# A change to a kernel

A Trainium2 kernel in Tile for eight cores. Each change is traced through the code before it is run; then its result is given, and at the end why.

## The inputs

From the reference program:

~~~python
kernel_name = 'mk_adj_ffn_d1_adj_r2_f63699'
~~~

The reference program's inputs, by name, type and shape, before any split over the cores:

~~~text
x: bfloat16 [16, 512, 128]
adj: bfloat16 [16, 512, 512]
L0_gnn_Wq: bfloat16 [128, 128]
L0_gnn_Wk: bfloat16 [128, 128]
L0_gnn_Wv: bfloat16 [128, 128]
L0_gnn_Wo: bfloat16 [128, 128]
L0_gnn_bo: bfloat16 [128]
L0_ffn_router_w: bfloat16 [8, 128]
L0_ffn_w1: bfloat16 [8, 341, 128]
L0_ffn_w2: bfloat16 [8, 128, 341]
L0_ffn_w3: bfloat16 [8, 341, 128]
~~~

## The kernel

This version passes the check below. Lines that stand in the diff are not repeated here, as marked.

~~~python
from concourse import mybir
from concourse.libnrt import PhysicalAddress, get_dma_mask_from_physical, logical_to_physical_core_id
from concourse.masks import make_identity
BF = mybir.dt.bfloat16
F32 = mybir.dt.float32
U32 = mybir.dt.uint32
ALU = mybir.AluOpType
ACT = mybir.ActivationFunctionType
AX = mybir.AxisListType
SH = ("core_a", "core_b", "hbm")
GROUPS = [list(range(8))]
H = 341
KT = [(0, 128), (128, 128), (256, 85)]
W3O = 342
W2O = 684
SIG = 2.0**-59
LSIG = 40.8956838
WC = 1068
def input_shard_spec():
    return {
        "x": (SH, None, None),
        "adj": (SH, None, None),
        "L0_ffn_w1": (SH, None, None),
        "L0_ffn_w2": (SH, None, None),
        "L0_ffn_w3": (SH, None, None),
    }
def kernel(tc, ins, outs):
    nc = tc.nc
    x, adj, out = ins["x"], ins["adj"], outs[0]
    V, S, G, PE, SP = nc.vector, nc.scalar, nc.gpsimd, nc.tensor, nc.sync
    ET = mybir.EngineType
# ... lines 32 to 38 stand in the diff
        x_sb = cp.tile([128, 2, 4, 128], BF, name="x_sb")
        wn = cp.tile([128, 4, 128], BF, name="wn")
        rw = cp.tile([8, 128], BF, name="rw")
        bo_b = cp.tile([128, 128], BF, name="bo_b")
        adj_sb = cp.tile([128, 2, 4, 512], BF, name="adj_sb")
        w13 = cp.tile([128, 2, 3, 128], BF, name="w13")
        w2n = cp.tile([128, H], BF, name="w2n")
        warm = cp.tile([128, 1], F32, name="warm")
        ident = cp.tile([128, 128], BF, name="ident")
        identf = cp.tile([128, 128], F32, name="identf")
        mhalf = cp.tile([128, 4], F32, name="mhalf")
        eps6 = cp.tile([128, 1], F32, name="eps6")
        epsl = cp.tile([128, 1], F32, name="epsl")
        sel4 = cp.tile([128, 4], BF, name="sel4")
        krow = cp.tile([128, 1], F32, name="krow")
        iota8i = cp.tile([128, 8], mybir.dt.int32, name="iota8i")
        iota8 = cp.tile([128, 8], F32, name="iota8")
        wqT = cp.tile([128, 2, 4, 32], BF, name="wqT")
        wkT = cp.tile([128, 2, 4, 32], BF, name="wkT")
        wvT = cp.tile([128, 128], BF, name="wvT")
        wo_pad = cp.tile([128, 2, 4, 32], BF, name="wo_pad")
        woT = cp.tile([128, 2, 128], BF, name="woT")
        rwT = cp.tile([128, 8], F32, name="rwT")
        wown = cp.tile([128, WC], BF, name="wown")
        wall = cp.tile([128, 8, WC], BF, name="wall")
        qT = cp.tile([128, 2, 2, 512], BF, name="qT")
        kT = cp.tile([128, 2, 2, 512], BF, name="kT")
        vp = cp.tile([128, 2, 4, 8, 32], BF, name="vp")
        adjT = cp.tile([128, 2, 4, 512], BF, name="adjT")
        nmT = cp.tile([128, 2, 512], BF, name="nmT")
        x2 = cp.tile([128, 2, 4, 128], F32, name="x2")
        xb = cp.tile([128, 2, 4, 128], F32, name="xb")
        xn2T = cp.tile([128, 2, 512], BF, name="xn2T")
        gd = nc.dram_tensor("gd", [2, 8, 4, 128], BF)
        gb = cp.tile([128, 2, 4096], BF, name="gb")
        gates = cp.tile([128, 2, 4, 8], BF, name="gates")
        ys = cp.tile([128, 2, 512], BF, name="ys")
        every = cp.tile([128, 2, 8, 512], BF, name="every")
        V.memset(warm[:], 0.0)
        S.dma_start(out=wn[:, 0], in_=ins["L0_gnn_Wq"][:, :])
        SP.dma_start(out=x_sb[:, 0], in_=x[0].rearrange("(p t) c -> p t c", t=4))
        SP.dma_start(out=wn[:, 1], in_=ins["L0_gnn_Wk"][:, :])
        SP.dma_start(out=adj_sb[:, 0], in_=adj[0].rearrange("(p t) k -> p t k", t=4))
        S.activation(warm[:], warm[:], ACT.Exp)
        SP.dma_start(out=wn[:, 2], in_=ins["L0_gnn_Wv"][:, :])
        SP.dma_start(out=x_sb[:, 1], in_=x[1].rearrange("(p t) c -> p t c", t=4))
        SP.dma_start(out=adj_sb[:, 1], in_=adj[1].rearrange("(p t) k -> p t k", t=4))
        for i, n in enumerate(["w1", "w3"]):
            w = ins["L0_ffn_" + n]
            SP.dma_start(out=w13[:, i, 0:2], in_=w[0, 0:256].rearrange("(k p) c -> p k c", p=128))
            SP.dma_start(out=w13[0:85, i, 2], in_=w[0, 256:341])
        SP.dma_start(out=w2n[:], in_=ins["L0_ffn_w2"][0])
        SP.dma_start(out=wn[:, 3], in_=ins["L0_gnn_Wo"][:, :])
        SP.dma_start(out=rw[:], in_=ins["L0_ffn_router_w"][:, :])
        SP.dma_start(
            out=bo_b[:], in_=ins["L0_gnn_bo"][:].rearrange("(o c) -> o c", o=1).to_broadcast([128, 128])
        )
        make_identity(nc, ident[:])
        G.memset(mhalf[:], -0.5)
        G.memset(eps6[:], 1e-6)
        G.memset(epsl[:], 1e-6 * SIG)
        V.memset(wqT[:], 0.0)
# ... lines 101 to 112 stand in the diff
            G.memset(wown[:, 341:342], 0.0)
            G.memset(wown[:, 683:684], 0.0)
# ... lines 115 to 123 stand in the diff
                PE.transpose(pw[:, i * 128 : i * 128 + 128], wn[:, i], ident[:])
            S.activation(
                wqT[:, :, :, 0:16], pw[:, 0:128].rearrange("p (g h d) -> p g h d", g=2, d=16), ACT.Copy, scale=0.25
            )
            S.copy(wkT[:, :, :, 0:16], pw[:, 128:256].rearrange("p (g h d) -> p g h d", g=2, d=16))
        def prep_v():
            pw = psb(BF, "pwv")
            PE.transpose(pw[:, 0:128], wn[:, 2], ident[:])
            S.copy(wvT[:], pw[:, 0:128])
        def prep_w13():
            pw2 = psb(BF, "pw2")
            for i in range(2):
                for k, (o, n) in enumerate(KT):
                    PE.transpose(pw2[:, i * 342 + o : i * 342 + o + n], w13[0:n, i, k], ident[0:n, 0:n])
            V.tensor_copy(
                wown[:, 0:684].rearrange("p (a n) -> p a n", a=2)[:, :, 0:341],
                pw2[:, 0:684].rearrange("p (a n) -> p a n", a=2)[:, :, 0:341],
            )
        def prep_w2():
            pw3 = psb(BF, "pw3")
            for k, (o, n) in enumerate(KT):
                PE.transpose(pw3[0:n, k * 128 : k * 128 + 128], w2n[:, o : o + n], ident[:])
            V.tensor_copy(wown[:, W2O : W2O + 256], pw3[:, 0:256])
            V.tensor_copy(wown[0:85, W2O + 256 : W2O + 384], pw3[0:85, 256:384])
        def prep_wo():
            V.tensor_copy(wo_pad[:, :, :, 0:16], wn[:, 3].rearrange("p (g h d) -> p g h d", g=2, d=16))
            pw4 = psb(BF, "pw4")
            for g in range(2):
                PE.transpose(
                    pw4[:, g * 128 : g * 128 + 128], wo_pad[:, g].rearrange("p h d -> p (h d)"), ident[:]
                )
            PE.transpose(pw4[:, 256:264], rw[:], ident[0:8, 0:8])
            V.tensor_copy(woT[:], pw4[:, 0:256].rearrange("p (g c) -> p g c", g=2))
            V.tensor_copy(rwT[:], pw4[:, 256:264])
        def ln_stats(src, tag):
            st = wp.tile([128, 4, 6], F32, name="st" + tag, tag="st")
            mv = wp.tile([128, 4, 2], F32, name="mv" + tag, tag="mv")
            rs = wp.tile([128, 4], F32, name="rs" + tag, tag="rs")
            for t in range(4):
                V.bn_stats(st[:, t], src[:, t])
            for t in range(4):
# ... lines 165 to 171 stand in the diff
                V.tensor_scalar(xn[:, t], src[:, t], mv[:, t, 0:1], rs[:, t : t + 1], ALU.subtract, ALU.mult)
        xnT = {}
        def ln1(b):
            xnT[b] = wp.tile([128, 512], BF, name="xnT", tag="xnT", bufs=2)
            xn = wp.tile([128, 4, 128], BF, name="xn", tag="xn", bufs=2)
            mv, rs = ln_stats(x_sb[:, b], "a%d" % b)
            ln_rstd(mv, rs)
            return xn, mv, rs
# ... lines 180 to 198 stand in the diff
                PE.matmul(
                    p[:, t * 128 : t * 128 + 128], xnT[b][:, t * 128 : t * 128 + 128], wvT[:], start=(t == 0), stop=(t == 3)
                )
            V.tensor_copy(vp[:, b, :, :, 0:16], p[:, 0:512].rearrange("p (t h d) -> p t h d", t=4, d=16))
        def adj_prep(b, half, eng):
            p = psb(BF, "padj")
            for kk in range(2):
                kt = half * 2 + kk
                for qt in range(4):
                    PE.transpose(
                        p[:, (kk * 4 + qt) * 128 : (kk * 4 + qt) * 128 + 128],
                        adj_sb[:, b, qt].rearrange("p (k t) -> p t k", t=4)[:, kt],
                        ident[:],
                    )
            d = adjT[:, b, half * 2 : half * 2 + 2].rearrange("p a q -> p (a q)")
            if eng is S:
                S.activation(d, p[:, 0:1024], ACT.Identity, bias=epsl[:], scale=SIG)
            else:
                V.tensor_scalar(d, p[:, 0:1024], 1e-6, SIG, ALU.add, ALU.mult)
        gr = {}
        def gram():
            pg = gr[0] = psb(F32, "pgram")
            for i, w in enumerate((wqT, wkT)):
                for g in range(2):
                    m = w[:, g].rearrange("p h d -> p (h d)")
                    PE.matmul(
                        pg[:, (i * 2 + g) * 128 : (i * 2 + g) * 128 + 128], m, m, start=(i + g == 0), stop=(i + g == 2)
                    )
# ... lines 227 to 233 stand in the diff
                    pg[h * 32 : h * 32 + 32, 0:512].rearrange("p (a n) -> p a n", a=4)[:, :, h * 32 : h * 32 + 32],
                    AX.X,
                    ALU.add,
# ... lines 237 to 257 stand in the diff
                    q_, k_ = qT[:, :, 0], kT[:, :, 0]
                else:
                    mv, rs = ln_stats(x_sb[:, 1], "f")
                    V.tensor_scalar(rs[:], mv[:, :, 1], 1e-5, None, ALU.add)
                    S.activation(rs[:], rs[:], ACT.Sqrt)
                    V.reciprocal(rs[:], rs[:])
                    xn = wp.tile([128, 4, 128], BF, name="xnm", tag="xn", bufs=2)
                    ln_apply(x_sb[:, 1], xn, mv, rs)
                    pt = psb(BF, "ptm")
                    for t in range(4):
                        PE.transpose(pt[:, t * 128 : t * 128 + 128], xn[:, t], ident[:])
                    xm = wp.tile([128, 512], BF, name="xm", tag="xm", bufs=1)
# ... lines 270 to 285 stand in the diff
                for t in range(4):
                    la = wp.tile([128, 512], F32, name="la", tag="la", bufs=2)
                    S.activation(la[:], adj_sb[:, b, t], ACT.Ln, bias=eps6[:])
                    mx = wp.tile([128, 8], F32, name="mx", tag="mx", bufs=2)
                    for g in range(2):
                        for h in range(4):
                            p = psb(F32, "psm")
                            PE.matmul(
                                p[:, 0:512],
                                q_[h * 32 : h * 32 + 32, g, t * 128 : t * 128 + 128],
                                k_[h * 32 : h * 32 + 32, g],
                                start=True,
                                stop=True,
                            )
                            sm = wp.tile([128, 512], F32, name="sm", tag="sm", bufs=2)
                            V.tensor_tensor(
                                sm[:].rearrange("q (t p) -> q t p", t=4),
                                p[:, 0:512].rearrange("q (t p) -> q t p", t=4),
                                la[:].rearrange("q (p t) -> q t p", t=4),
                                ALU.add,
                            )
                            V.tensor_reduce(mx[:, g * 4 + h : g * 4 + h + 1], sm[:], AX.X, ALU.max)
                    V.tensor_scalar(
                        nmn[:, t, :, :, 16], mx[:].rearrange("p (g h) -> p g h", g=2), -1.0, LSIG, ALU.mult, ALU.add
                    )
                for g in range(2):
                    p = psb(BF, "pnm")
                    for t in range(4):
                        PE.transpose(
                            p[:, t * 128 : t * 128 + 128], nmn[:, t, g].rearrange("p h j -> p (h j)"), ident[:]
                        )
                    if b == 0:
                        V.tensor_tensor(qT[:, g, 0], qT[:, g, 0], p[:, 0:512], ALU.add)
                    else:
                        V.tensor_copy(nmT[:, g], p[:, 0:512])
            S.activation(warm[:], warm[:], ACT.Exp)
        oT = {}
        po = {}
        sp_ = {}
        pr_ = {}
        UN = [(b, g, kt, hp) for b in range(2) for g in range(2) for kt in range(4) for hp in range(2)]
        def smat(i):
# ... lines 328 to 334 stand in the diff
                    p[:, hh * 512 : hh * 512 + 512],
                    kT[h * 32 : h * 32 + 32, g, b, kt * 128 : kt * 128 + 128],
                    qT[h * 32 : h * 32 + 32, g, b],
                    start=True,
                    stop=True,
                )
            sp_[i] = p
# ... lines 342 to 349 stand in the diff
                pr_[i // 2][:, hp * 2 : hp * 2 + 2],
                ex[:],
                adjT[:, b, kt : kt + 1].to_broadcast([128, 2, 512]),
                ALU.mult,
            )
        def pv(j):
            if j < 0:
                return
            b, g, kt, _ = UN[2 * j]
            if kt == 0:
                po[b, g] = pa.tile([128, 512], F32, name="po", tag="acc")
            pr = pr_.pop(j)
            for h in range(4):
                PE.matmul(
                    po[b, g][h * 32 : h * 32 + 32, :],
                    vp[:, b, kt, g * 4 + h],
                    pr[:, h],
                    start=(kt == 0),
# ... lines 368 to 376 stand in the diff
                    pd[:, t * 4 : t * 4 + 4], ob[:, t * 128 : t * 128 + 128], sel4[:], start=(t == 0), stop=(t == 3)
                )
            rf = wp.tile([128, 16], F32, name="rf", tag="rf")
# ... lines 380 to 395 stand in the diff
            G.tensor_tensor(
                xb[:, b], x_sb[:, b], bo_b[:].rearrange("p (o c) -> p o c", o=1).to_broadcast([128, 4, 128]), ALU.add
            )
        def post_a(b):
            p = psb(F32, "pwo")
            n = 0
            for t in range(4):
                for g in range(2):
                    PE.matmul(
                        p[:, t * 128 : t * 128 + 128],
                        oT[b, g][:, t * 128 : t * 128 + 128],
                        woT[:, g],
                        start=(n == 0),
                        stop=(n == 7),
# ... lines 410 to 427 stand in the diff
            pl = psb(F32, "pl")
            for t in range(4):
                PE.matmul(
                    pl[:, t * 8 : t * 8 + 8], xfT[:, t * 128 : t * 128 + 128], rwT[:], start=(t == 0), stop=(t == 3)
                )
            T = lambda n: wp.tile([128, 4, 8], F32, name=n, tag=n, bufs=2)
# ... lines 434 to 449 stand in the diff
            V.tensor_scalar(er[:], et[:], -1.0, 1.0, ALU.mult, ALU.add)
            V.reciprocal(er[:], er[:])
            V.scalar_tensor_tensor(ee[:], et[:], 1.0, er[:], ALU.add, ALU.mult)
            zz = wp.tile([128, 4], F32, name="zz", tag="zz", bufs=2)
            V.tensor_reduce(zz[:], ee[:], AX.X, ALU.add)
            V.tensor_tensor(m1[:], m1[:], ee[:], ALU.mult)
            z2 = wp.tile([128, 4], F32, name="z2", tag="z2", bufs=2)
            V.tensor_reduce(z2[:], m1[:], AX.X, ALU.add)
            V.scalar_tensor_tensor(z2[:], zz[:], 1e-9, z2[:], ALU.mult, ALU.add)
            V.reciprocal(z2[:], z2[:])
# ... lines 460 to 469 stand in the diff
                out=gb[:, b],
                in_=gd[b : b + 1].rearrange("o e t p -> o (e t p)").to_broadcast([128, 4096]),
            )
        py = {}
        FT = [(b, e, k) for b in range(2) for e in range(8) for k in range(3)]
        xg_ = {}
        ph_ = {}
        hh_ = {}
        def xgate(b, e, eng):
# ... lines 479 to 501 stand in the diff
            o, n = KT[k]
            if e == 0 and k == 0:
                py[b] = pa.tile([128, 512], F32, name="py", tag="acc")
            hh = hh_.pop(i)
            for t in range(4):
                PE.matmul(
                    py[b][:, t * 128 : t * 128 + 128],
                    hh[0:n, t * 128 : t * 128 + 128],
                    wall[0:n, e, W2O + k * 128 : W2O + k * 128 + 128],
# ... lines 511 to 624 stand in the diff
                b, e, k = FT[i]
# ... lines 626 to 642 stand in the diff
~~~

## The check

Each version is built for the chip and then run in the instruction-level simulator with its race detector on. The run must end, and the outputs must be finite and agree with the reference within bounds. A version can fail by a data race, a semaphore race, a deadlock, NaN or inf, wrong values, a read of memory that it has not written, or a refusal by the build. The simulator fills memory that was never written with NaN and refuses most reads of bytes that still belong to an earlier tile. Tile gives a tile its slot at its first write; tiles of one tag take their slots in the order in which the code first writes them, while other ready work may be reordered; a deadlock over slots is found when the kernel is built. The race detector takes semaphore waits and drains, with what follows from them, as order. Queue order serves between TensorE's matmuls and transposes, except in the row-tile case below; on another engine it does not order a compute instruction's write after an earlier compute instruction's read, whatever the distance. It also counts as data races, when nothing orders them, two engines on one PSUM bank and 32-partition quadrant, reads included; two matmuls from different row tiles of one tiling mode into one bank and quadrant; and two Pool instructions in which different Q7 cores both read or both write the same 16 partitions, the cores being counted from each operand's start partition. A wait on an engine's compute instruction covers its earlier compute instructions. Most reads of SBUF or PSUM bytes last written under another tensor's name are refused, padding included.

## Change 1, to the kernel above

~~~diff
--- before.py
+++ after.py
@@ -32,7 +32,6 @@
     with (
         tc.sbuf_pool(name="const", bufs=1) as cp,
         tc.sbuf_pool(name="work", bufs=3) as wp,
-        tc.psum_pool(name="ps", bufs=3) as ps,
         tc.psum_pool(name="acc", bufs=2) as pa,
         tc.manual_schedule(engines={ET.PE, ET.Activation, ET.DVE, ET.Pool}),
     ):
@@ -101,12 +100,14 @@
         V.memset(wkT[:], 0.0)
         V.memset(vp[:, 0], 0.0)
         V.memset(vp[:, 0, :, :, 16:17], 1.0)
-        V.memset(nmT[:], 0.0)
         i32 = ident[:].rearrange("p (h j) -> p h j", j=32)[:, :, 16]
         V.tensor_copy(identf[:], ident[:])
         V.tensor_copy(sel4[:], i32)
         V.tensor_reduce(krow[:], i32, AX.X, ALU.add)
+        G.memset(every[:, 0].bitcast(F32), 0.0)
         def late_consts():
+            G.memset(nmT[:], 0.0)
+            G.memset(every[:, 1].bitcast(F32), 0.0)
             G.memset(vp[:, 1], 0.0)
             G.memset(vp[:, 1, :, :, 16:17], 1.0)
             G.memset(wo_pad[:], 0.0)
@@ -115,9 +116,12 @@
             G.memset(wown[:, W2O + 256 : W2O + 384], 0.0)
             G.iota(iota8i[:], pattern=[[1, 8]], base=0, channel_multiplier=0)
             G.tensor_copy(iota8[:], iota8i[:])
-        def psb(dt=F32, name="big"):
-            n = 1024 if dt == F32 else 2048
-            return ps.tile([128, n], dt, name=name, tag="big")
+        pools = {}
+        def psb(dt=F32, name="m"):
+            n = 512 if dt == F32 else 1024
+            if "m" in pools:
+                return pools["m"].tile([128, n], dt, name=name, tag="m")
+            return pa.tile([128, n], dt, name=name, tag="acc")
         def prep_qkv():
             pw = psb(BF, "pw")
             for i in range(2):
@@ -165,7 +169,7 @@
                 V.bn_aggr(mv[:, t], st[:, t])
             return mv, rs
         def ln_rstd(mv, rs):
-            G.tensor_scalar(rs[:], mv[:, :, 1], 1e-5, None, ALU.add)
+            V.tensor_scalar(rs[:], mv[:, :, 1], 1e-5, None, ALU.add)
             G.tensor_tensor(rs[:], rs[:], mhalf[:], ALU.pow)
         def ln_apply(src, xn, mv, rs):
             for t in range(4):
@@ -180,19 +184,26 @@
         def ln1b(b, a):
             xn, mv, rs = a
             ln_apply(x_sb[:, b], xn, mv, rs)
+        def ln1c(b, a):
+            xn = a[0]
             pt = psb(BF, "pt")
             for t in range(4):
                 PE.transpose(pt[:, t * 128 : t * 128 + 128], xn[:, t], ident[:])
             V.tensor_copy(xnT[b][:], pt[:, 0:512])
-        def qk(b, g):
-            p = psb(F32, "pqk")
-            PE.matmul(p[:, 0:512], wqT[:, g].rearrange("p h d -> p (h d)"), xnT[b][:], start=True, stop=True)
-            PE.matmul(p[:, 512:1024], wkT[:, g].rearrange("p h d -> p (h d)"), xnT[b][:], start=True, stop=True)
+        pqk = {}
+        def qk_mm(b, g):
+            pk = psb(F32, "pk")
+            pq = psb(F32, "pq")
+            PE.matmul(pk[:], wkT[:, g].rearrange("p h d -> p (h d)"), xnT[b][:], start=True, stop=True)
+            PE.matmul(pq[:], wqT[:, g].rearrange("p h d -> p (h d)"), xnT[b][:], start=True, stop=True)
+            pqk[b, g] = pq, pk
+        def q_ev(b, g):
             if b == 0:
-                S.copy(qT[:, g, b], p[:, 0:512])
+                S.copy(qT[:, g, b], pqk[b, g][0][:])
             else:
-                V.tensor_tensor(qT[:, g, b], p[:, 0:512], nmT[:, g], ALU.add)
-            V.tensor_scalar(kT[:, g, b], p[:, 512:1024], krow[:], None, ALU.add)
+                V.tensor_tensor(qT[:, g, b], pqk[b, g][0][:], nmT[:, g], ALU.add)
+        def k_ev(b, g):
+            V.tensor_scalar(kT[:, g, b], pqk[b, g][1][:], krow[:], None, ALU.add)
         def vproj(b):
             p = psb(F32, "pv")
             for t in range(4):
@@ -227,7 +238,7 @@
         def score_flag():
             pg = gr[0]
             rr = cp.tile([128, 2, 2], F32, name="rr")
-            rm = cp.tile([128, 2], BF, name="rm")
+            rm = gr[1] = cp.tile([128, 2], BF, name="rm")
             for h in range(4):
                 V.tensor_reduce(
                     rr[h * 32 : h * 32 + 32].rearrange("p a b -> p (a b)"),
@@ -237,21 +248,17 @@
                     apply_absolute_value=True,
                 )
             V.tensor_tensor(rm[:], rr[:, :, 0], rr[:, :, 1], ALU.max)
+        def score_flag2():
+            pg, rm = psb(F32, "pgmax"), gr[1]
             for i in range(2):
                 PE.matmul(
-                    pg[0:1, 512 + i * 128 : 640 + i * 128], rm[:, i : i + 1], ident[:], start=(i == 0), stop=(i == 1)
+                    pg[0:1, i * 128 : 128 + i * 128], rm[:, i : i + 1], ident[:], start=(i == 0), stop=(i == 1)
                 )
             r2 = cp.tile([1, 2], F32, name="r2")
             fl = cp.tile([1, 1], mybir.dt.int32, name="fl")
-            V.tensor_reduce(r2[:], pg[0:1, 512:768].rearrange("p (a n) -> p a n", a=2), AX.X, ALU.max)
+            V.tensor_reduce(r2[:], pg[0:1, 0:256].rearrange("p (a n) -> p a n", a=2), AX.X, ALU.max)
             V.tensor_scalar(fl[:], r2[:, 0:1], r2[:, 1:2], 0.0605, ALU.mult, ALU.is_gt)
-            rv = nc.values_load(
-                fl[:],
-                min_val=0,
-                max_val=1,
-                skip_runtime_bounds_check_because="the comparison writes 0 or 1",
-            )
-            return rv
+            return fl
         def true_max():
             for b in range(2):
                 if b == 0:
@@ -270,16 +277,10 @@
                     V.tensor_copy(xm[:], pt[:, 0:512])
                     qkm = wp.tile([128, 2, 2, 512], BF, name="qkm", tag="qkm", bufs=1)
                     for g in range(2):
-                        p = psb(F32, "pqkm")
                         for i, w in enumerate((wqT, wkT)):
-                            PE.matmul(
-                                p[:, i * 512 : i * 512 + 512],
-                                w[:, g].rearrange("p h d -> p (h d)"),
-                                xm[:],
-                                start=True,
-                                stop=True,
-                            )
-                            V.tensor_copy(qkm[:, i, g], p[:, i * 512 : i * 512 + 512])
+                            p = psb(F32, "pqkm")
+                            PE.matmul(p[:], w[:, g].rearrange("p h d -> p (h d)"), xm[:], start=True, stop=True)
+                            V.tensor_copy(qkm[:, i, g], p[:])
                     q_, k_ = qkm[:, 0], qkm[:, 1]
                 nmn = wp.tile([128, 4, 2, 4, 32], BF, name="nmn", tag="nmn", bufs=1)
                 V.memset(nmn[:], 0.0)
@@ -328,7 +329,7 @@
             if i >= 32:
                 return
             b, g, kt, hp = UN[i]
-            p = psb(F32, "ps")
+            p = pools["s"].tile([128, 1024], F32, name="ps", tag="s")
             for hh in range(2):
                 h = hp * 2 + hh
                 PE.matmul(
@@ -342,8 +343,8 @@
         def expu(i):
             b, g, kt, hp = UN[i]
             if hp == 0:
-                pr_[i // 2] = wp.tile([128, 4, 512], BF, name="pr", tag="pr")
-            ex = wp.tile([128, 2, 512], BF, name="ex", tag="ex", bufs=4)
+                pr_[i // 2] = wp.tile([128, 4, 512], BF, name="pr", tag="pr", bufs=5)
+            ex = wp.tile([128, 2, 512], BF, name="ex", tag="ex", bufs=6)
             S.activation(ex[:].rearrange("p a q -> p (a q)"), sp_.pop(i)[:], ACT.Exp)
             E = G if i in POOLU else V
             E.tensor_tensor(
@@ -368,9 +369,15 @@
                     stop=(kt == 3),
                 )
         nrm = {}
-        def norm_a(b, g):
+        def norm_a(b, g, eng):
             ob = wp.tile([128, 512], BF, name="ob", tag="ob")
-            V.tensor_copy(ob[:], po[b, g][:])
+            if eng is S:
+                S.copy(ob[:], po[b, g][:])
+            else:
+                V.tensor_copy(ob[:], po[b, g][:])
+            nrm[b, g] = ob
+        def norm_b(b, g):
+            ob = nrm[b, g]
             pd = psb(F32, "pd")
             for t in range(4):
                 PE.matmul(
@@ -380,16 +387,20 @@
             rd = wp.tile([128, 16, 32], BF, name="rd", tag="rd")
             V.reciprocal(rf[:], pd[:, 0:16])
             V.tensor_copy(rd[:], rf[:].rearrange("p (a o) -> p a o", o=1).to_broadcast([128, 16, 32]))
-            for t in range(4):
-                PE.matmul(
-                    pd[:, 512 + t * 128 : 512 + t * 128 + 128],
+            nrm[b, g] = ob, rd
+        def norm_c(b, g):
+            ob, rd = nrm[b, g]
+            pd = psb(F32, "pd2")
+            for t in range(4):
+                PE.matmul(
+                    pd[:, t * 128 : t * 128 + 128],
                     rd[:, t * 4 : t * 4 + 4].rearrange("p h j -> p (h j)"),
                     ident[:],
                     start=(t == 0),
                     stop=(t == 3),
                 )
             o = wp.tile([128, 512], BF, name="o", tag="o", bufs=4)
-            V.tensor_tensor(o[:], ob[:], pd[:, 512:1024], ALU.mult)
+            V.tensor_tensor(o[:], ob[:], pd[:], ALU.mult)
             oT[b, g] = o
         pst = {}
         def post_xb(b):
@@ -410,18 +421,30 @@
                     )
                     n += 1
             V.tensor_tensor(x2[:, b], xb[:, b], p[:, 0:512].rearrange("p (t c) -> p t c", t=4), ALU.add)
+        def post_a2(b):
             mv, rs = ln_stats(x2[:, b], "b%d" % b)
             ln_rstd(mv, rs)
             pst[b] = (mv, rs)
         def post_b(b):
             xnf = wp.tile([128, 4, 128], F32, name="xnf", tag="xnf", bufs=2)
-            ln_apply(x2[:, b], xnf, *pst[b])
+            mv, rs = pst[b]
+            E = G if b else V
+            for t in range(4):
+                E.tensor_scalar(
+                    xnf[:, t], x2[:, b, t], mv[:, t, 0:1], rs[:, t : t + 1], ALU.subtract, ALU.mult
+                )
+            pst[b] = xnf
+        def post_b2(b):
+            xnf = pst[b]
             pt = psb(F32, "pt2")
             for t in range(4):
                 PE.transpose(pt[:, t * 128 : t * 128 + 128], xnf[:, t], identf[:])
             xfT = wp.tile([128, 512], F32, name="xfT", tag="xfT", bufs=2)
-            S.copy(xfT[:], pt[:, 0:512])
-            V.tensor_copy(xn2T[:, b], pt[:, 0:512])
+            S.copy(xfT[:], pt[:])
+            if b:
+                S.copy(xn2T[:, b], pt[:])
+            else:
+                G.tensor_copy(xn2T[:, b], xfT[:])
             pst[b] = xfT
         def post_c(b):
             xfT = pst[b]
@@ -434,16 +457,19 @@
             lg, tv, tf, ee, et, er, m1, m2 = [T(n) for n in ("lg", "tv", "tf", "ee", "et", "er", "m1", "m2")]
             ti = wp.tile([128, 4, 8], U32, name="ti", tag="ti", bufs=2)
             V.tensor_copy(lg[:].rearrange("p t e -> p (t e)"), pl[:, 0:32])
+            pst[b] = (lg, tv, tf, ee, et, er, m1, m2, ti)
+        def post_c2(b):
+            lg, tv, tf, ee, et, er, m1, m2, ti = pst[b]
             for t in range(4):
                 V.max(tv[:, t], lg[:, t])
                 V.max_index(ti[:, t], tv[:, t], lg[:, t])
             V.tensor_tensor(ee[:], lg[:], tv[:, :, 0:1].to_broadcast([128, 4, 8]), ALU.subtract)
             S.activation(et[:], ee[:], ACT.Tanh, scale=0.5)
-            V.tensor_copy(tf[:], ti[:])
+            G.tensor_copy(tf[:], ti[:])
             i8 = iota8[:].rearrange("p (o e) -> p o e", o=1).to_broadcast([128, 4, 8])
             V.tensor_tensor(m1[:], i8, tf[:, :, 0:1].to_broadcast([128, 4, 8]), ALU.is_equal)
             V.tensor_tensor(m2[:], i8, tf[:, :, 1:2].to_broadcast([128, 4, 8]), ALU.is_equal)
-            V.tensor_tensor(m1[:], m1[:], m2[:], ALU.add)
+            G.tensor_tensor(m1[:], m1[:], m2[:], ALU.add)
             pst[b] = (ee, et, er, m1)
         def post_d(b):
             ee, et, er, m1 = pst[b]
@@ -460,10 +486,12 @@
             V.tensor_tensor(
                 gates[:, b], m1[:], z2[:].rearrange("p (t o) -> p t o", o=1).to_broadcast([128, 4, 8]), ALU.mult
             )
+        def post_d2(b):
             pg = psb(BF, "pg")
             PE.transpose(pg[0:32, 0:128], gates[:, b].rearrange("p t e -> p (t e)"), ident[:])
             gt = wp.tile([32, 128], BF, name="gt", tag="gt", bufs=2)
             V.tensor_copy(gt[:], pg[0:32, 0:128])
+            pst[b] = gt
             for t in range(4):
                 SP.dma_start(out=gd[b, :, t], in_=gt[t * 8 : t * 8 + 8])
             SP.dma_start(
@@ -479,23 +507,37 @@
             xg = wp.tile([128, 512], BF, name="xg", tag="xg", bufs=4)
             eng.tensor_tensor(xg[:], xn2T[:, b], gb[:, b, e * 512 : e * 512 + 512], ALU.mult)
             xg_[b, e] = xg
+        def xgate_pe(b, e):
+            pgb = psb(F32, "pgb")
+            for t in range(4):
+                PE.matmul(
+                    pgb[:, t * 128 : t * 128 + 128],
+                    ident[0:32, t * 8 + e : t * 8 + e + 1].to_broadcast([32, 128]),
+                    pst[b][:],
+                    start=(t == 0),
+                    stop=(t == 3),
+                )
+            xg = wp.tile([128, 512], BF, name="xg", tag="xg", bufs=4)
+            V.tensor_tensor(xg[:], xn2T[:, b], pgb[:], ALU.mult)
+            xg_[b, e] = xg
         def ffn_in(i):
             if i >= 48:
                 return
             b, e, k = FT[i]
             o, n = KT[k]
-            ph = psb(F32, "ph")
-            PE.matmul(ph[0:n, 0:512], wall[:, e, o : o + n], xn2T[:, b], start=True, stop=True)
-            PE.matmul(ph[0:n, 512:1024], wall[:, e, W3O + o : W3O + o + n], xg_[b, e][:], start=True, stop=True)
-            ph_[i] = ph
+            p1 = pools["h"].tile([128, 512], F32, name="p1", tag="h")
+            p3 = pools["h"].tile([128, 512], F32, name="p3", tag="h")
+            PE.matmul(p1[0:n], wall[:, e, o : o + n], xn2T[:, b], start=True, stop=True)
+            PE.matmul(p3[0:n], wall[:, e, W3O + o : W3O + o + n], xg_[b, e][:], start=True, stop=True)
+            ph_[i] = p1, p3
         def ffn_act(i):
             b, e, k = FT[i]
             o, n = KT[k]
-            ph = ph_.pop(i)
+            p1, p3 = ph_.pop(i)
             sl = wp.tile([128, 512], BF, name="sl", tag="sl")
-            S.activation(sl[0:n], ph[0:n, 0:512], ACT.Silu)
+            S.activation(sl[0:n], p1[0:n], ACT.Silu)
             hh = wp.tile([128, 512], BF, name="hh", tag="hh")
-            V.tensor_tensor(hh[0:n], sl[0:n], ph[0:n, 512:1024], ALU.mult)
+            V.tensor_tensor(hh[0:n], sl[0:n], p3[0:n], ALU.mult)
             hh_[i] = hh
         def ffn_out(i):
             b, e, k = FT[i]
@@ -511,114 +553,139 @@
                     start=(e == 0 and k == 0 and t == 0),
                     stop=(e == 7 and k == 2 and t == 3),
                 )
+        def root_of(arm):
+            return logical_to_physical_core_id(arm.logical - arm.logical % 8, arm.node_id_4, trn_type="TRN2")
         def final_send(b, cc):
             V.tensor_tensor(ys[:, b], py[b][:], x2[:, b].rearrange("p t c -> p (t c)"), ALU.add)
-            G.tensor_copy(every[:, b, 0], ys[:, b])
-            recv = cc.sems[b]
             for arm in tc.SwitchCoreId([ET.Pool], n=256):
                 rank = arm.logical % 8
-                root = logical_to_physical_core_id(arm.logical - rank, arm.node_id_4, trn_type="TRN2")
+                root = root_of(arm)
                 if rank:
                     pa_ = PhysicalAddress.from_phys(root, node_id=arm.node_id_4)
                     cc.remote_dma(
                         every[:, b, rank],
                         ys[:, b],
-                        remote_sem=recv,
+                        remote_sem=cc.sems[b],
                         pid=pa_.pnc,
                         routing_id=pa_.rid,
                         dma_engine_mask=get_dma_mask_from_physical(arm.pa.phys, root),
                     )
-                else:
+        def final_recv(b, cc):
+            S.copy(every[:, b, 0], ys[:, b])
+            for arm in tc.SwitchCoreId([ET.Pool], n=256):
+                root = root_of(arm)
+                if arm.logical % 8 == 0:
                     cc.wait_entry_barrier(synchronizes=[every[:, b, 1:8]])
                     inc = 0
                     for r in range(1, 8):
                         ph = logical_to_physical_core_id(arm.logical + r, arm.node_id_4, trn_type="TRN2")
                         inc += bin(get_dma_mask_from_physical(ph, root)).count("1")
-                    cc.wait_inc(recv, inc, acquire=[every[:, b, 1:8]])
+                    cc.wait_inc(cc.sems[b], inc, acquire=[every[:, b, 1:8]])
             SP.dma_start(
                 out=out.rearrange("(r b) (p t) c -> b p r (t c)", b=2, t=4)[b],
                 in_=every[:, b],
             )
-        POOLU = {2, 6, 10, 14, 18, 22, 26, 30}
-        a0 = ln1(0)
-        prep_qkv()
-        ln1b(0, a0)
-        gram()
-        qk(0, 0)
-        rv = score_flag()
-        qk(0, 1)
-        adj_prep(0, 0, S)
-        with tc.If(rv, preferred_fallthrough_block=False):
-            true_max()
-        smat(0)
-        smat(1)
-        late_consts()
-        prep_v()
-        vproj(0)
+        POOLU = {i for i in range(1, 30) if i % 3 == 1}
         st = {}
-        def at(i):
-            if i == 0:
-                adj_prep(0, 1, V)
-            elif i == 3:
-                st["a1"] = ln1(1)
-            elif i == 5:
-                ln1b(1, st["a1"])
-            elif i == 7:
-                qk(1, 0)
-            elif i == 8:
-                vproj(1)
-            elif i == 9:
-                qk(1, 1)
-            elif i == 10:
-                norm_a(0, 0)
-            elif i == 11:
-                prep_w13()
-            elif i == 12:
-                prep_w2()
-            elif i == 13:
-                adj_prep(1, 0, V)
-            elif i == 14:
-                prep_wo()
-            elif i == 15:
-                adj_prep(1, 1, V)
-                post_xb(0)
-            elif i == 18:
-                norm_a(0, 1)
-            elif i == 19:
-                post_a(0)
-            elif i == 22:
-                post_b(0)
-            elif i == 23:
-                post_c(0)
-            elif i == 24:
-                post_d(0)
-            elif i == 26:
-                norm_a(1, 0)
-                G.memset(every[:].bitcast(F32), 0.0)
+        def a1(k):
+            st["a1"] = ln1(1)
+        AT = {
+            0: [lambda: adj_prep(0, 1, V)],
+            1: [prep_v],
+            2: [lambda: vproj(0)],
+            3: [lambda: st.update(a=ln1(1))],
+            5: [lambda: ln1b(1, st["a"])],
+            6: [lambda: ln1c(1, st["a"])],
+            7: [lambda: qk_mm(1, 0), lambda: q_ev(1, 0)],
+            8: [lambda: k_ev(1, 0)],
+            9: [lambda: qk_mm(1, 1), lambda: q_ev(1, 1)],
+            10: [lambda: k_ev(1, 1)],
+            11: [lambda: adj_prep(1, 0, V)],
+            12: [lambda: norm_a(0, 0, V)],
+            13: [lambda: norm_b(0, 0)],
+            14: [prep_w13],
+            15: [lambda: norm_c(0, 0), lambda: post_xb(0)],
+            16: [prep_w2],
+            17: [prep_wo],
+            18: [lambda: adj_prep(1, 1, V)],
+            19: [lambda: norm_a(0, 1, V)],
+            20: [lambda: norm_b(0, 1)],
+            21: [lambda: vproj(1)],
+            22: [lambda: norm_c(0, 1)],
+            23: [lambda: post_a(0)],
+            24: [lambda: post_a2(0)],
+            26: [lambda: post_b(0)],
+            27: [lambda: post_b2(0)],
+            28: [lambda: post_c(0), lambda: norm_a(1, 0, V)],
+            29: [lambda: post_c2(0), lambda: norm_b(1, 0)],
+            31: [lambda: post_d(0), lambda: norm_c(1, 0)],
+        }
         def step(i):
             expu(i)
             smat(i + 2)
             if i % 2 == 1:
-                pv((i - 3) // 2)
-            at(i)
-        for i in range(13):
-            step(i)
-        with tc.collective(replica_groups=GROUPS, shared_outs=[wall[:]], sems=1) as cc:
-            (recv,) = cc.sems
-            inc = cc.remote_dma_broadcast_einops(wall[:], wown[:], remote_sem=recv, repeat="R p f -> S p R f")
-            for i in range(13, 30):
+                pv((i - 5) // 2)
+            for f in AT.get(i, []):
+                f()
+        with (
+            tc.psum_pool(name="pss", bufs=2) as pools["s"],
+            tc.psum_pool(name="psm", bufs=2) as pools["m"],
+        ):
+            st["a"] = ln1(0)
+            prep_qkv()
+            gram()
+            score_flag()
+            ln1b(0, st["a"])
+            ln1c(0, st["a"])
+            fl = score_flag2()
+            qk_mm(0, 0)
+            q_ev(0, 0)
+            k_ev(0, 0)
+            qk_mm(0, 1)
+            q_ev(0, 1)
+            k_ev(0, 1)
+            adj_prep(0, 0, V)
+            rv = nc.values_load(
+                fl[:], min_val=0, max_val=1, skip_runtime_bounds_check_because="the comparison writes 0 or 1"
+            )
+            with tc.If(rv, preferred_fallthrough_block=False):
+                true_max()
+            smat(0)
+            smat(1)
+            late_consts()
+            for i in range(17):
                 step(i)
-            cc.wait_inc(recv, inc, acquire=[wall[:]])
-        step(30)
-        step(31)
-        pv(15)
-        xgate(0, 0, V)
-        xgate(0, 1, V)
-        xgate(0, 2, V)
-        post_xb(1)
-        with tc.collective(replica_groups=GROUPS, shared_outs=[every[:]], sems=2) as cc:
+            with tc.collective(replica_groups=GROUPS, shared_outs=[wall[:]], sems=1) as cc:
+                (recv,) = cc.sems
+                inc = cc.remote_dma_broadcast_einops(wall[:], wown[:], remote_sem=recv, repeat="R p f -> S p R f")
+                for i in range(17, 32):
+                    step(i)
+                cc.wait_inc(recv, inc, acquire=[wall[:]])
+            pv(14)
+            post_d2(0)
+            pv(15)
+            for e in range(3):
+                xgate_pe(0, e)
+        pools.pop("m")
+        FA = {
+            0: [lambda: norm_a(1, 1, S)],
+            1: [lambda: post_xb(1)],
+            2: [lambda: norm_b(1, 1)],
+            4: [lambda: norm_c(1, 1)],
+            6: [lambda: post_a(1)],
+            7: [lambda: post_a2(1)],
+            10: [lambda: post_b(1)],
+            12: [lambda: post_b2(1)],
+            14: [lambda: post_c(1)],
+            15: [lambda: post_c2(1)],
+            17: [lambda: post_d(1)],
+            18: [lambda: post_d2(1)],
+        }
+        with (
+            tc.psum_pool(name="psh", bufs=6, reuse_waits="tile") as pools["h"],
+            tc.collective(replica_groups=GROUPS, shared_outs=[every[:]], sems=2) as cc,
+        ):
             ffn_in(0)
-            norm_a(1, 1)
             ffn_in(1)
             for i in range(48):
                 ffn_act(i)
@@ -626,17 +693,14 @@
                 if k == 0:
                     n = b * 8 + e + 3
                     if n < 16:
-                        xgate(n // 8, n % 8, V if n == 8 else G)
-                if i == 1:
-                    post_a(1)
-                elif i == 3:
-                    post_b(1)
-                elif i == 5:
-                    post_c(1)
-                elif i == 7:
-                    post_d(1)
+                        xgate(n // 8, n % 8, G)
                 ffn_in(i + 2)
                 ffn_out(i)
+                for f in FA.get(i, []):
+                    f()
                 if i == 23:
                     final_send(0, cc)
+                if i == 36:
+                    final_recv(0, cc)
             final_send(1, cc)
+            final_recv(1, cc)
~~~

### Trace

1. The diff, hunk by hunk.
- Pools: `ps` goes; `pa` ("acc", bufs=2) stays. `psb` now returns one-bank tiles, from "m" if open, else from "acc".
- Constants: `nmT` and `every[:, 1]` memsets move to Pool in `late_consts`; `every[:, 0]` is zeroed on Pool earlier.
- `ln_rstd`: the add moves to Vector. `ln1b` splits off `ln1c`. `qk` becomes `qk_mm`, `q_ev`, `k_ev`.
- `score_flag` splits; `pgmax` is a new tile. `true_max` takes one bank per product.
- `smat` uses pool "s" (two banks); `pr` gets 5 slots, `ex` 6.
- `norm_a` splits into a, b, c; `post_a` to `post_d` split; the gate DMAs into `gd` and `gb` now sit in `post_d2`.
- `xgate_pe` is new, with PSUM `pgb`. FFN tiles `p1`, `p3` come from "h".
- `final_send` splits into send and recv.
- The schedule becomes tables `AT` and `FA`; the lag of `pv` grows from 3 to 5; the collective for `wall` opens at step 17.

2. PSUM space. Attention: "acc" 2 banks, "s" 2 x 2 = 4 banks, "m" 2 banks, total 8. FFN: "acc" 2 plus "h" 6, total 8. A partition has 8 banks of 2 KiB, and each new matmul output is at most 512 fp32, one bank. The space fits exactly.

3. Can the "acc" slots deadlock in the FFN? `po[1,0]` is freed by `norm_a(1, 0, V)` at step 28, so `py[0]` can take its slot at `ffn_out(0)`. `po[1,1]` is read by `norm_a(1, 1, S)` after trip 0. Then `pd` (2), `pd2` (4), `pwo` (6), `pt2` (12), `pl` (14) and `pg` (18) take the second slot in turn. Each is read by Vector or Scalar in its own trip, before the next first write: for example `V.reciprocal(rf[:], pd[:, 0:16])` at 2 precedes `pd2` at 4. `py[1]` is first written at trip 24, after `gt` has copied `pg` at 18. No cycle appears.

4. `xgate_pe(0, e)`: who writes `pst[0]`? `post_d2(0)` runs after `pv(14)` and sets `pst[b] = gt`, a [32, 128] tile. The stationary operand is column `t * 8 + e` of `ident[0:32]`, broadcast to 128, so each output row is row `t * 8 + e` of `gt`, the gate for expert e. Vector reads one PSUM input, `pgb`, and one SBUF input. The values and operands are right.

5. New Pool operands. `G.tensor_copy(xn2T[:, b], xfT[:])` reads SBUF, where the old copy read `pt`. `G.tensor_copy(tf[:], ti[:])` and the `m1` add are SBUF too. `E = G if b else V` in `post_b` takes `x2`, `mv`, `rs`, all SBUF. Pool touches no PSUM here.

6. `wown` before the broadcast. `prep_w13` is at step 14, `prep_w2` at 16, and the collective opens after `range(17)`, so both precede it in the code. The padding memsets are in `late_consts`. The read is covered.

7. Does the attention schedule feed `pv` in time? `pv((i - 5) // 2)` runs at odd i, before `for f in AT.get(i, [])`. At i=5 it is `pv(0)`, and `vproj(0)` ran at 2. At i=21 it is `pv(8)`, whose `UN[16]` is (1, 0, 0, 0). It reads `vp[:, 1, 0, 0..3]`. The write `V.tensor_copy(vp[:, b, :, :, 0:16], ...)` for b=1 is in `vproj(1)`, which is `AT[21]`, after that read. The bytes hold what `late_consts` put there: zeros, with 1.0 in column 16. So key tile 0 of group 0, batch 1, contributes nothing to the numerator but counts in the denominator. Tile keeps the write after the read, so nothing repairs this. The values are finite and wrong; `pv(9)` at 23 sees the right data.

8. The other attention inputs for batch 1: `smat(16)` comes in step 14, after `q_ev(1, 0)` at 7 and `k_ev(1, 0)` at 8. `expu(16)` needs `adjT` half 0, written at 11; `expu(20)` needs half 1, written at 18. Those arrive in time.

9. Does `gb` arrive before `xgate` reads it? The FFN loop runs `xgate(n // 8, n % 8, G)` when k is 0, with n = b * 8 + e + 3. Trip 0: n=3, `xgate(0, 3, G)`; `gb[:, 0]` was requested in `post_d2(0)`. Trip 12: n=7, still batch 0. Trip 15: e=5, n=8, so `xgate(1, 0, G)`, which reads `gb[:, 1, 0:512]` and `xn2T[:, 1]`.

10. `xn2T[:, 1]` was written at trip 12 by `post_b2(1)`. The only printed writer of `gb[:, 1]` is the DMA in `post_d2(1)`, which is `FA[18]`. `FA` functions run at the end of their trip. At trip 15 even the logits' selection, `post_c2(1)`, is still to come in that same trip.

11. Might a dependency make Pool wait for that DMA? Tile orders accesses to the same bytes in the order the code writes them: the read at 15 comes first, so the later DMA is held behind it. In the earlier kernel `post_d(1)` stood at trip 7, ahead of 15; moving the gate DMA to 18 lost that. Trip 18 repeats the fault with n=9, since `xgate(1, 1, G)` comes before `FA[18]`. From trip 21 the reads follow the DMA.

12. What do the bytes hold? `gb` is a const tile of its own; `post_d2(0)` writes `gb[:, 0]` only, and no memset covers half 1. The bytes are unwritten under that name, on every schedule: NaN fill, or an earlier tile's bytes.

13. Remaining: the send and receive of `every`. `G.memset(every[:, 1]...)` is in `late_consts`, before the second collective opens. `S.copy(every[:, b, 0], ys[:, b])` writes rank 0's own row, disjoint from the `every[:, b, 1:8]` acquired, and the output DMA follows the wait. The printed lines show no fault there.

14. Two certain faults stand. The zero `vp` at step 21 runs earlier but stays finite and would show only in the output comparison. The read of `gb[:, 1]` in trip 15, three trips before its DMA, is caught when it executes, ahead of any comparison. The forecast is a read of memory that was never written.

Verdict before the run: it reads memory that it has not written, or goes out of bounds (chance of passing: 3 in 100).

### Result

The version read memory that it had not written, or went out of bounds.

~~~text
concourse.bass_interp.WorkerFailure: Worker process crashed during simulation: 1 (exit code 1), 2 (exit code 1), 3 (exit code 1), 4 (exit code 1), 5 (exit code 1), 6 (exit code 1), 7 (exit code 1), 8 (exit code 1)
Worker 1 raised RuntimeError: Attempt to read data for sbuf tensor gb_138 (id: 39) accessed memory that's uninitialized
(The other workers' errors are in this exception's `raised`, and on stderr.)
~~~

## Trying a fix

Steps 9 to 12 found it: `gb_138` is `gb`, whose half 1 `xgate(1, 0, G)` reads in trip 15 before `FA[18]` fills it. All eight workers stop there. Step 7's late `vproj(1)` and `late_consts` zeroing `nmT` after `true_max` are kindred order slips.

~~~diff
--- before.py
+++ after.py
@@ -106,6 +106,6 @@
         V.tensor_reduce(krow[:], i32, AX.X, ALU.add)
         G.memset(every[:, 0].bitcast(F32), 0.0)
+        G.memset(nmT[:], 0.0)
         def late_consts():
-            G.memset(nmT[:], 0.0)
             G.memset(every[:, 1].bitcast(F32), 0.0)
             G.memset(vp[:, 1], 0.0)
@@ -610,6 +610,5 @@
             18: [lambda: adj_prep(1, 1, V)],
             19: [lambda: norm_a(0, 1, V)],
-            20: [lambda: norm_b(0, 1)],
-            21: [lambda: vproj(1)],
+            20: [lambda: norm_b(0, 1), lambda: vproj(1)],
             22: [lambda: norm_c(0, 1)],
             23: [lambda: post_a(0)],
@@ -675,10 +674,10 @@
             6: [lambda: post_a(1)],
             7: [lambda: post_a2(1)],
-            10: [lambda: post_b(1)],
-            12: [lambda: post_b2(1)],
-            14: [lambda: post_c(1)],
-            15: [lambda: post_c2(1)],
-            17: [lambda: post_d(1)],
-            18: [lambda: post_d2(1)],
+            8: [lambda: post_b(1)],
+            10: [lambda: post_b2(1)],
+            11: [lambda: post_c(1)],
+            12: [lambda: post_c2(1)],
+            13: [lambda: post_d(1)],
+            14: [lambda: post_d2(1)],
         }
         with (
~~~

`post_d2(1)` at trip 14 puts the `gb[:, 1]` DMA ahead of both early reads, 15 and 18. `vproj(1)` at 20 precedes `pv(8)`, and the `nmT` memset now precedes the conditional write. Tile counts and slot order in "acc" stay; in "m" the order of `pd` and `pv` also stays. The main risk is a hidden fault in the split send and receive, which the first run never reached. Chance of passing: 77 in 100.

The patched version passed the check.

The run confirms that the patched version passes; it was not run on a chip. The patch cures the fault: the DMA into `gb[:, 1]` now precedes every read. It gives up some of the spacing between the batch 1 stages. "All eight workers stop there" goes too far: all eight crashed, but only worker 1's error is printed. The `vproj(1)` and `nmT` hunks were never run alone, so neither is proven.

## Why change 1 failed

The rule comes from the check: most reads of bytes never written are refused, and Pool's read of `gb[:, 1]` is one of them. Tile orders accesses to the same bytes as the code writes them, so it cannot put a later-written DMA ahead of a read of the bytes that it writes. Before the change, the gate DMA stood inside `post_d(1)`, and the code's order alone protected the reads. A chip would multiply batch 1's experts 0 and 1 by whatever `gb` held, giving wrong gates (not run).

The trace in hindsight. The forecast was right, for the right cause. Steps 9 to 12 decided it and hold. The recounts agree: trip 15 is e=5, trip 21 is n=10, `pv(8)` falls at step 21, and PSUM totals 8 banks in both phases.

The second fault, in step 7, stands in the code; no run shows it. The patched version lacks it.

The trace missed one hazard: `late_consts` clears `nmT` after `true_max` may have written it, which would lose batch 1's maxima if the branch is taken (not run). The patched version puts that memset back ahead of the branch. The first result settles that neither a deadlock nor a build refusal came first.

To carry over. When a change spreads a producer chain over a table of loop trips, compute the trip of each consumer and of the final DMA, and note whether table entries run before or after the consumer within a trip.
